# A change to a kernel

A Trainium2 kernel in raw Bass. Each change is traced through the code before it is run; then its result is given, and at the end why.

## The inputs

From the reference program:

~~~python
kernel_name = 'mk_conv_seq_d1_conv_nhwc128_r2_e515cf'
_drawn_inputs = setup_inputs
def setup_inputs(seed: int=0):
    np.random.seed(seed)
    _w = jnp.asarray
    def _rec_inputs():
        import jax
        import jax.numpy as jnp
        _gk = jax.random.key(seed)
        x = -0.0002928 + 1 * jax.random.normal(jax.random.fold_in(_gk, 1), (8, 32, 32, 64), jnp.float32)
        return x
    x = _rec_inputs()
    def _L0_conv_setup():
        import jax, jax.numpy as jnp
        import numpy as np
        GROUPS = 8
        EPS = 1e-05
        def group_norm(x, gamma, beta):
            B, H, W, C = x.shape
            g = GROUPS
            xg = x.reshape(B, H, W, g, C // g)
            mean = jnp.mean(xg, axis=(1, 2, 4), keepdims=True)
            var = jnp.var(xg, axis=(1, 2, 4), keepdims=True)
            xg = (xg - mean) / jnp.sqrt(var + EPS)
            return gamma * xg.reshape(B, H, W, C) + beta
        key = jax.random.key(seed)
        ks = jax.random.split(key, 6)
        B, H, W, C = (8, 32, 32, 64)
        s = 1.0 / np.sqrt(C)
        return {'x': jax.random.normal(ks[0], (B, H, W, C), jnp.float32), 'gamma': jnp.ones((C,), jnp.float32), 'beta': jnp.zeros((C,), jnp.float32), 'wq': jax.random.normal(ks[1], (C, C), jnp.float32) * s, 'bq': jnp.zeros((C,), jnp.float32), 'wk': jax.random.normal(ks[2], (C, C), jnp.float32) * s, 'bk': jnp.zeros((C,), jnp.float32), 'wv': jax.random.normal(ks[3], (C, C), jnp.float32) * s, 'bv': jnp.zeros((C,), jnp.float32), 'wp': jax.random.normal(ks[4], (C, C), jnp.float32) * s, 'bp': jnp.zeros((C,), jnp.float32)}
    _L0_conv_all = _L0_conv_setup()
    _L0_conv_in = {k: v for k, v in _L0_conv_all.items() if k in ('gamma', 'beta', 'wq', 'bq', 'wk', 'bk', 'wv', 'bv', 'wp', 'bp')}
    del _L0_conv_all
    return {'x': x, 'L0_conv_gamma': _L0_conv_in['gamma'], 'L0_conv_beta': _L0_conv_in['beta'], 'L0_conv_wq': _L0_conv_in['wq'], 'L0_conv_bq': _L0_conv_in['bq'], 'L0_conv_wk': _L0_conv_in['wk'], 'L0_conv_bk': _L0_conv_in['bk'], 'L0_conv_wv': _L0_conv_in['wv'], 'L0_conv_bv': _L0_conv_in['bv'], 'L0_conv_wp': _L0_conv_in['wp'], 'L0_conv_bp': _L0_conv_in['bp']}
def setup_inputs(seed=0):
    import zlib
    import numpy as np
    out = dict(_drawn_inputs(seed))
    spreads = {'L0_conv_gamma': (1.0, 0.2),
     'L0_conv_beta': (0.0, 0.1),
     'L0_conv_bq': (0.0, 0.562),
     'L0_conv_bk': (0.0, 0.8),
     'L0_conv_bv': (0.0, 0.1),
     'L0_conv_bp': (0.0, 0.1)}
    factors = {}
    for name, (base, spread) in spreads.items():
        noise = np.random.default_rng([zlib.crc32(name.encode()), seed]).standard_normal(out[name].shape)
        drawn = base * np.exp(spread * noise) if base else spread * noise
        out[name] = jnp.asarray(drawn.astype(out[name].dtype))
    for name, factor in factors.items():
        out[name] = (out[name] * factor).astype(out[name].dtype)
    return out
~~~

## The kernel

This version passes the check below. Parts that the changes do not touch are left out, as marked.

~~~python
import numpy as np
import concourse.bass as bass
from concourse import mybir
from contextlib import ExitStack
def attention_block(nc, x, bp, beta, packed_in, x_turned, out):
    fp32 = mybir.dt.float32
    fp32r = mybir.dt.float32r
    ALU = mybir.AluOpType
    ACT = mybir.ActivationFunctionType
    AX = mybir.AxisListType
    BATCH, HEIGHT, WIDTH, C = x.shape
    PIXELS = HEIGHT * WIDTH
    P = 128
    T = PIXELS // P
    HALF = PIXELS // 2
    PAIRS = T // 2
    DEN_TILES = 4
    ROWS = P // DEN_TILES
    SCALE = float(C) ** -0.5
    EPS = 1e-5
    RING = 3
    SUMS = T - 1
    DMA = 16
    COLUMNS = 5
    CONSTS = 2 * P + COLUMNS
    x_nat = x.rearrange("b h w c -> b (h w) c").rearrange("b (p t) c -> b p (t c)", p=P)
    out_nat = out.rearrange("b h w c -> b (h w) c").rearrange("b (p t) c -> b p (t c)", p=P)
    def in_all_partitions(v):
        return v.rearrange("(o c) -> o c", o=1).to_broadcast([P, C])
    ctx = ExitStack()
    with ctx:
        def sb(name, shape, dt=fp32):
            return ctx.enter_context(nc.sbuf_tensor(name, shape, dt))
        def ps(name, shape):
            return ctx.enter_context(nc.psum_tensor(name, shape, fp32))
        def sem(name):
            return ctx.enter_context(nc.semaphore(name))
        packed = sb("packed", [P, packed_in.shape[1]])
        identity = packed[:, 0:P]
# ... lines 40 to 42 left out
        wk2 = packed[:, CONSTS + P:CONSTS + 2 * P]
        w_v_turned = packed[0:C, CONSTS + 2 * P:CONSTS + 2 * P + C]
        w_p = packed[0:C, CONSTS + 2 * P + C:CONSTS + 3 * P]
        minus_identity = sb("minus_identity", [P, P])
        w_vp = sb("w_vp", [P, P])
        w_vp_s = [sb(f"w_vp_s{u}", [P, P]) for u in range(2)]
        ones = sb("ones", [P, P])
        minus_ones = sb("minus_ones", [P, P])
        guard = sb("guard", [P, P], fp32r)
# ... lines 52 to 59 left out
        x_T = [sb(f"x_T{z}", [P, HALF]) for z in range(BATCH)]
# ... lines 61 to 63 left out
        minus_mean = sb("minus_mean", [P, BATCH])
# ... lines 65 to 67 left out
        gain_col = sb("gain_col", [P, BATCH])
        chunk_max = sb("chunk_max", [P, BATCH, T])
# ... lines 70 to 72 left out
        xn = [sb(f"xn{u}", [P, HALF]) for u in range(2)]
# ... lines 74 to 89 left out
        scores = [ps(f"scores{u}", [P, PIXELS]) for u in range(2)]
        wide = ps("wide", [P, PIXELS])
        attn = ps("attn", [P, HALF])
        misc = ps("misc", [P, HALF])
        consts_loaded = sem("consts_loaded")
# ... lines 95 to 103 left out
        guard_done = sem("guard_done")
        half_done = sem("half_done")
        zeros_done = sem("zeros_done")
        rows_cleared = sem("rows_cleared")
        minus_identity_done = sem("minus_identity_done")
        biases_made = sem("biases_made")
        bias_qk_done = sem("bias_qk_done")
        w_vp_done = sem("w_vp_done")
# ... lines 112 to 115 left out
        sum_T_done = sem("sum_T_done")
        mean_made = sem("mean_made")
        first_mean_done = sem("first_mean_done")
        mean_done = sem("mean_done")
        squares_done = sem("squares_done")
        var_made = sem("var_made")
        var_eps_done = sem("var_eps_done")
# ... lines 123 to 128 left out
        xn_done = sem("xn_done")
        first_mean_row_made = sem("first_mean_row_made")
        rows_made = sem("rows_made")
        centred_done = sem("centred_done")
        scaled_done = sem("scaled_done")
        residual_done = sem("residual_done")
# ... lines 135 to 143 left out
        keys_done = sem("keys_done")
# ... lines 145 to 150 left out
        max_done = sem("max_done")
        maxT_made = sem("maxT_made")
        maxT_copied = sem("maxT_copied")
        scores_made = sem("scores_made")
# ... lines 155 to 169 left out
        def pixels(ap):
            return ap.rearrange("p (t c) -> p t c", t=T)
        def per_channel(ap):
            return ap.unsqueeze(1).to_broadcast([P, T, C])
        def exists(b):
            return b < BATCH
        def flip_of(b, i):
            return (i + 1) % 2 if b == 0 else i % 2
        def last_outcome(tt):
            return scores[tt // 2][:, tt % 2 * HALF:tt % 2 * HALF + P]
        MEAN_ROW = slice(2 * P, 2 * P + C)
        GAIN_ROW = slice(2 * P + C, 3 * P)
        FIRST_GAIN_ROW = slice(3 * P, 3 * P + C)
        BIAS_ROW = slice(3 * P + C, 4 * P)
        LAST = BATCH - 1
# ... lines 185 to 187 left out
            def load_turned(z):
                sp.dma_start(x_T[z][:, :], x_turned[z]).then_inc(xT_loaded[z], DMA)
            def load_x(z):
                sp.dma_start(values[z][:, :], x_nat[z]).then_inc(x_loaded[z], DMA)
            def place_max(p):
                sp.wait_ge(maxT_copied, p)
                if p <= 2:
                    sp.wait_ge(rows_cleared, 2)
                else:
                    sp.wait_ge(scores_made, T * (p - 1))
                for row in (0, C):
                    sp.dma_start(max_rows[p % 2][row:row + 1, :].bitcast(fp32).rearrange("o (t q) -> o t q", t=T),
                                 max_T[p % 2][:, :].bitcast(fp32)).then_inc(max_placed[p % 2], DMA)
            def store(b):
                sp.wait_ge(y_done, b + 1)
                sp.dma_start(out_nat[b], y_out[b % 2][:, :]).then_inc(y_stored[b % 2], DMA)
# ... lines 204 to 229 left out
        def _(pool):
            def rstd_of(z):
                pool.wait_ge(var_eps_done, z + 1)
                nc.gpsimd.tensor_tensor(rstd[:, z:z + 1], var_eps[:, z:z + 1], minus_half[:, :],
                                        ALU.pow).then_inc(rstd_done, 1)
            def first_steps(s):
                pool.wait_ge(keys_done, s + 1)
                nc.gpsimd.tensor_tensor(step[s][:, :], keys[s][:, P:HALF], keys[s][:, 0:HALF - P],
                                        ALU.subtract).then_inc(first_step_done, 1)
            def split_first(s):
                if s == 0:
                    pool.wait_ge(k_first_hi_done, 1)
                    pool.wait_ge(keys_done, 1)
                else:
                    pool.wait_ge(k_hi_done, s)
                if s >= RING:
                    pool.wait_ge(scores_made, T * (s - RING + 1))
                nc.gpsimd.tensor_tensor(first_lo[s % RING][:, :], keys[s % 2][:, 0:P],
                                        k_hi[s % RING][:, 0:P].bitcast(fp32), ALU.subtract).then_inc(first_lo_done, 1)
            def split_step(s):
                pool.wait_ge(step_hi_done, s + 1)
                nc.gpsimd.tensor_tensor(step_lo[s % RING][:, :], step[s % 2][:, :],
                                        step_hi[s % RING][:, :].bitcast(fp32), ALU.subtract).then_inc(step_lo_done, 1)
            def sum_probs(b, i):
                if i == 1:
                    pool.wait_ge(exp_done, T * b + 2)
                    if b >= 2:
                        pool.wait_ge(den_made, b - 1)
                    so_far = probs[0]
                else:
                    pool.wait_ge(exp_done, T * b + i + 1)
                    pool.wait_ge(sum_done, SUMS * b + i - 1)
                    so_far = prob_sum[b % 2]
                nc.gpsimd.tensor_tensor(prob_sum[b % 2][:, :], so_far[:, :], probs[i][:, :],
                                        ALU.add).then_inc(sum_done, 1)
# ... lines 265 to 268 left out
            rstd_of(0)
            pool.wait_ge(rows_loaded, 2 * DMA)
            nc.gpsimd.tensor_tensor(beta_bp[:, :], beta_all[:, :], bp_all[:, :], ALU.add).then_inc(beta_bp_done, 1)
            rstd_of(1)
            first_steps(0)
            split_first(0)
            for x_half in range(2):
                half = slice(x_half * HALF, (x_half + 1) * HALF)
                pool.wait_ge(q_first_done, x_half + 1)
                nc.gpsimd.tensor_tensor(q_lo[0][:, half], q_first[:, half], q_hi[0][:, half].bitcast(fp32),
                                        ALU.subtract).then_inc(q_first_lo_done, 1)
            split_step(0)
            first_steps(1)
            split_first(1)
            split_step(1)
            for b in range(LAST):
                s, z = b + 2, b + 3
                for i in range(1, T):
                    sum_probs(b, i)
                    if b == 0 and i == 1:
                        rstd_of(2)
                if exists(z):
                    rstd_of(z)
                if exists(s):
# ... lines 293 to 295 left out
        def _(act):
            def sum_turned(z):
                act.wait_ge(xT_loaded[z], DMA)
                if z > 1:
                    act.wait_ge(sum_T_done, z - 1)
                nc.scalar.activation(unused[0][:, :], x_T[z][:, :], ACT.Copy,
                                     accum_out=sum_T[:, z:z + 1]).then_inc(sum_T_done, 1)
            def copy_mean(z):
                act.wait_ge(mean_made, z + 1)
                if z == 3:
                    act.wait_ge(var_eps_done, z)
                if z > 3:
                    act.wait_ge(den_made, z - 3)
                nc.scalar.copy(minus_mean[:, z:z + 1], misc[:, 2 * P:2 * P + 1]).then_inc(mean_done, 1)
            def sum_squares(z):
                if z < 2:
                    act.wait_ge(first_mean_done, z + 1)
                else:
                    act.wait_ge(mean_done, z - 1)
                if z > 0:
                    act.wait_ge(squares_done, z)
                nc.scalar.activation(unused[1][:, :], x_T[z][:, :], ACT.Square, bias=minus_mean[:, z:z + 1],
                                     accum_out=square_sum[:, z:z + 1]).then_inc(squares_done, 1)
            def gain_of(s):
                act.wait_ge(rstd_done, s + 1)
                nc.scalar.activation(gain_col[:, s:s + 1], rstd[:, s:s + 1], ACT.Identity,
                                     scale=gamma_col).then_inc(gain_done, 1)
            def round_q(s, x_half, made_in):
                half = slice(x_half * HALF, (x_half + 1) * HALF)
                if x_half == 0:
                    act.wait_ge(q_made, s + 1)
                nc.scalar.activation(q_hi[s % RING][:, half], made_in, ACT.Identity,
                                     bias=bias_q[:, 0:1]).then_inc(q_hi_done, 1)
            def copy_keys(s, made_in):
                act.wait_ge(k_made, s + 1)
                if s == 0:
                    act.wait_ge(k_first_hi_done, 1)
                if s >= 2:
                    act.wait_ge(first_lo_done, s - 1)
                nc.scalar.activation(keys[s % 2][:, :], made_in, ACT.Identity,
                                     bias=bias_k[:, 0:1]).then_inc(keys_done, 1)
            def round_k(s):
                act.wait_ge(keys_done, s + 1)
                nc.scalar.copy(k_hi[s % RING][:, :], keys[s % 2][:, :]).then_inc(k_hi_done, 1)
            def round_step(s):
                if s < 2:
                    act.wait_ge(first_step_done, s + 1)
                else:
                    act.wait_ge(step_done, s - 1)
                nc.scalar.copy(step_hi[s % RING][:, :], step[s % 2][:, :]).then_inc(step_hi_done, 1)
            def exp_tile(b, i):
                act.wait_ge(scores_made, T * b + i + 1)
                if b > 0:
                    act.wait_ge(pv_done, T * (b - 1) + i + 1)
                    act.wait_ge(sum_done, SUMS * (b - 1) + max(i, 1))
                nc.scalar.activation(probs[i][:, :], scores[flip_of(b, i)][:, :], ACT.Exp,
                                     scale=SCALE).then_inc(exp_done, 1)
            def copy_attn(b):
                act.wait_ge(pv_done, T * b + T)
                if b >= 2:
                    act.wait_ge(y_made, b - 1)
                nc.scalar.copy(attn_T[b % 2][:, :], attn[:, :]).then_inc(attn_copied, 1)
            def copy_den(b, made_in):
                act.wait_ge(den_made, b + 1)
                if b >= 2:
                    act.wait_ge(den_turned, b - 1)
                nc.scalar.copy(den_rows[b % 2][:, :], made_in[:, 0:PIXELS // DEN_TILES]).then_inc(den_copied, 1)
            def scale_w_vp(b):
                if b >= 2:
                    act.wait_ge(y_made, b - 1)
                if b == 0:
                    act.wait_ge(first_gain_done, 1)
                else:
                    act.wait_ge(gain_done, b)
                nc.scalar.activation(w_vp_s[b % 2][:, :], w_vp[:, :], ACT.Identity,
                                     scale=gain_col[:, b:b + 1]).then_inc(w_vp_s_done, 1)
            act.wait_ge(ones_done, 1)
            nc.scalar.activation(table_use[:, :], ones[:, 0:1], ACT.Exp)
            act.wait_ge(consts_loaded, DMA)
            nc.scalar.activation(minus_identity[:, :], identity, ACT.Identity, scale=-1.0).then_inc(minus_identity_done, 1)
            sum_squares(0)
            sum_turned(1)
            act.wait_ge(biases_made, 1)
            act.wait_ge(zeros_done, 1)
            for rows in (slice(0, C), slice(C, P)):
                nc.scalar.copy(w_vp[rows, rows], wide[rows, 0:C]).then_inc(w_vp_done, 1)
            sum_squares(1)
            act.wait_ge(q_made, 1)
# ... lines 384 to 391 left out
            for x_half in range(2):
                half = slice(x_half * HALF, (x_half + 1) * HALF)
                act.wait_ge(q_hi_done, x_half + 1)
                nc.scalar.activation(q_first[:, half], scores[1][:, half], ACT.Identity,
                                     bias=bias_q[:, 0:1]).then_inc(q_first_done, 1)
            act.wait_ge(first_mean_done, 2)
            nc.scalar.activation(centred_T[:, :], x_T[1][:, :], ACT.Identity,
                                 bias=minus_mean[:, 1:2]).then_inc(centred_T_done, 1)
            act.wait_ge(centred_T_done, 1)
            act.wait_ge(gain_done, 1)
            nc.scalar.activation(xn[1][:, :], centred_T[:, :], ACT.Identity,
                                 scale=gain_col[:, 1:2]).then_inc(second_xn_done, 1)
            round_step(0)
            sum_turned(2)
            copy_keys(1, attn[:, :])
            round_k(1)
            copy_mean(2)
            round_q(1, 0, attn[:, :])
            round_q(1, 1, misc[:, :])
            round_step(1)
            for b in range(BATCH):
                s, z = b + 2, b + 3
                if b > 0:
                    copy_attn(b - 1)
                exp_tile(b, 0)
                if b == 0:
                    sum_squares(2)
                exp_tile(b, 1)
                if exists(z):
                    sum_turned(z)
                exp_tile(b, 2)
                if b > 0 and exists(s):
                    gain_of(s)
                exp_tile(b, 3)
                if exists(z):
                    copy_mean(z)
                if b == LAST:
                    scale_w_vp(b - 1)
                if b > 0:
                    copy_den(b - 1, misc)
                exp_tile(b, 4)
                if b == 0:
                    gain_of(s)
                if exists(z):
                    sum_squares(z)
                exp_tile(b, 5)
                if 0 < b < LAST:
                    scale_w_vp(b - 1)
# ... lines 440 to 461 left out
        def _(dve):
            def add_eps(z, minus_variance):
                dve.wait_ge(var_made, z + 1)
                if z >= 3:
                    dve.wait_ge(maxT_made, z - 2)
                nc.vector.tensor_scalar(var_eps[:, z:z + 1], minus_variance, -1.0, EPS, ALU.mult,
                                        ALU.add).then_inc(var_eps_done, 1)
            def normalise(s):
                dve.wait_ge(gain_done, s)
                dve.wait_ge(mean_done, s - 1)
                dve.wait_ge(q_made, s - 1)
                dve.wait_ge(k_made, s - 1)
                nc.vector.tensor_scalar(xn[s % 2][:, :], x_T[s][:, :], minus_mean[:, s:s + 1], gain_col[:, s:s + 1],
                                        ALU.add, ALU.mult).then_inc(xn_done, 1)
            def centre(s):
                dve.wait_ge(x_loaded[s], DMA)
                if s == 0:
                    dve.wait_ge(first_mean_row_made, 1)
                else:
                    dve.wait_ge(rows_made, s)
                    if s >= 2:
                        dve.wait_ge(den_turned, s - 1)
                nc.vector.tensor_tensor(pixels(values[s][:, :]), pixels(values[s][:, :]), per_channel(misc[:, MEAN_ROW]),
                                        ALU.add).then_inc(centred_done, 1)
            def scale(s):
                dve.wait_ge(rows_made, max(s, 1))
                dve.wait_ge(centred_done, s + 1)
                gain_row = misc[:, FIRST_GAIN_ROW if s == 0 else GAIN_ROW]
                nc.vector.tensor_tensor(pixels(residual[s][:, :]), pixels(values[s][:, :]), per_channel(gain_row),
                                        ALU.mult).then_inc(scaled_done, 1)
            def add_bias(s):
                dve.wait_ge(scaled_done, s + 1)
                nc.vector.tensor_tensor(pixels(residual[s][:, :]), pixels(residual[s][:, :]),
                                        per_channel(misc[:, BIAS_ROW]), ALU.add).then_inc(residual_done, 1)
            def split_q(s, x_half, made_in):
                half = slice(x_half * HALF, (x_half + 1) * HALF)
                dve.wait_ge(q_hi_done, 2 * s + x_half + 1)
                nc.vector.scalar_tensor_tensor(q_lo[s % RING][:, half], made_in, bias_q[:, 0:1],
                                               q_hi[s % RING][:, half].bitcast(fp32), ALU.add,
                                               ALU.subtract).then_inc(q_lo_done, 1)
            def key_steps(s):
                dve.wait_ge(keys_done, s + 1)
                dve.wait_ge(step_lo_done, s - 1)
                nc.vector.scalar_tensor_tensor(step[s % 2][:, :], scores[0][:, P:HALF], bias_k[:, 0:1],
                                               keys[s % 2][:, 0:HALF - P], ALU.add,
                                               ALU.subtract).then_inc(step_done, 1)
            def reduce_chunk(p, j, made_in):
                if not exists(p):
                    return
                dve.wait_ge(chunk_made, T * p + j + 1)
                nc.vector.reduce_max(chunk_max[:, p, j:j + 1], made_in[:, :], AX.X).then_inc(max_done, 1)
            def copy_maxT(p):
                dve.wait_ge(maxT_made, p)
                if p >= 3:
                    dve.wait_ge(max_placed[p % 2], 2 * DMA * ((p - 1) // 2))
                nc.vector.tensor_copy(max_T[p % 2][:, :], misc[0:T, 0:P]).then_inc(maxT_copied, 1)
            def invert(b, made_in):
                dve.wait_ge(den_turned, b + 1)
                turned = made_in[:, 0:2 * P:ROWS].rearrange("p (k a c) -> p k a c", k=2, a=2)
                nc.vector.reciprocal(inv_den[:, b, :].rearrange("p (c k a) -> p k a c", c=2, k=2),
                                     turned).then_inc(inv_done, 1)
            def divide(b):
                dve.wait_ge(y_made, b + 1)
                dve.wait_ge(inv_done, b + 1)
                nc.vector.tensor_tensor(pixels(misc[:, :]), pixels(misc[:, :]),
                                        inv_den[:, b, :].unsqueeze(2).to_broadcast([P, T, C]),
                                        ALU.mult).then_inc(y_mul_done, 1)
            def finish(b):
                dve.wait_ge(y_mul_done, b + 1)
                dve.wait_ge(residual_done, b + 1)
                if b >= 2:
                    dve.wait_ge(y_stored[b % 2], DMA * (b // 2))
                nc.vector.tensor_tensor(y_out[b % 2][:, :], misc[:, :], residual[b][:, :],
                                        ALU.add).then_inc(y_done, 1)
            def sum_last(b, i):
                if i == 1:
                    dve.wait_ge(exp_done, T * b + 2)
                    dve.wait_ge(den_made, b - 1)
                    so_far = probs[0]
                else:
                    dve.wait_ge(exp_done, T * b + i + 1)
                    dve.wait_ge(last_sum_done, i - 1)
                    so_far = prob_sum[b % 2]
                nc.vector.tensor_tensor(prob_sum[b % 2][:, :], so_far[:, :], probs[i][:, :],
                                        ALU.add).then_inc(last_sum_done, 1)
# ... lines 547 to 581 left out
            for b in range(LAST):
# ... lines 583 to 588 left out
                    finish(b - 2)
                reduce_chunk(p, 1, wide)
                reduce_chunk(p, 2, wide)
                if b == 0:
                    add_eps(2, misc[:, 2 * P + 1:2 * P + 2])
                elif exists(s):
                    normalise(s)
                reduce_chunk(p, 3, wide)
                reduce_chunk(p, 4, wide)
                if b == 0:
                    normalise(s)
                if b > 0:
                    invert(b - 1, misc)
                centre(p)
                if b == 0:
                    scale(0)
                reduce_chunk(p, 5, wide)
                if b == 0:
                    add_bias(0)
                scale(p)
                reduce_chunk(p, 6, wide)
                add_bias(p)
                reduce_chunk(p, 7, wide)
                if exists(z):
                    add_eps(z, misc[:, 2 * P:2 * P + 1])
# ... lines 614 to 642 left out
        def _(pe):
            def column_halves():
                return slice(0, C), slice(C, P)
            def group_mean(z, to):
                for cols in column_halves():
                    product = nc.tensor.matmul(to[cols, :], minus_mean_of_group[:, cols], sum_T[:, z:z + 1], start=True,
                                               stop=True)
                product.then_inc(mean_made, 1)
            def group_variance(z, to):
                for cols in column_halves():
                    product = nc.tensor.matmul(to[cols, :], minus_mean_of_group[:, cols], square_sum[:, z:z + 1],
                                               start=True, stop=True)
                product.then_inc(var_made, 1)
            def in_row(col, to):
                return nc.tensor.matmul(to, col.to_broadcast([C, P]), identity[0:C, 0:C], start=True, stop=True)
            def rows_of(p):
                if p == 1:
                    in_row(gain_col[0:C, 0:1], misc[:, FIRST_GAIN_ROW])
                in_row(minus_mean[0:C, p:p + 1], misc[:, MEAN_ROW])
                in_row(gain_col[0:C, p:p + 1], misc[:, GAIN_ROW])
                nc.tensor.matmul(misc[:, BIAS_ROW], identity[0:C, 0:1].to_broadcast([C, P]), bias_out[0:C, :], start=True,
                                 stop=True).then_inc(rows_made, 1)
            def project_k(s, to):
                for cols in column_halves():
                    product = nc.tensor.matmul(to[cols, :], wk2[:, cols], xn[s % 2][:, :], start=True, stop=True)
                product.then_inc(k_made, 1)
            def project_q(s, to):
                for x_half in range(2):
                    rows = slice(x_half * C, (x_half + 1) * C)
                    product = nc.tensor.matmul(to[x_half], wq2[rows, :], xn[s % 2][rows, :], start=True, stop=True)
                product.then_inc(q_made, 1)
            def max_chunk(p, j, to):
                chunk = slice(j * P, (j + 1) * P)
                for r in range(2):
                    rows, half = slice(r * C, (r + 1) * C), slice(r * HALF, (r + 1) * HALF)
                    product = nc.tensor.matmul(to[:, half], q_hi[p % RING][rows, chunk], k_hi[p % RING][rows, :],
                                               start=True, stop=True)
                product.then_inc(chunk_made, 1)
            def next_max_chunk(p, j):
                if not exists(p):
                    return
                if j == 0:
                    pe.wait_ge(q_hi_done, 2 * p + 2)
                    pe.wait_ge(k_hi_done, p)
                pe.wait_ge(max_done, T * p + j)
                max_chunk(p, j, wide)
            def transpose_max(p):
                pe.wait_ge(max_done, T * p + T)
                nc.tensor.matmul(misc[0:T, 0:P], chunk_max[:, p, :], identity, start=True,
                                 stop=True).then_inc(maxT_made, 1)
            def score_terms(b, i, terms, final):
                tt, flip = i // 2, flip_of(b, i)
                u = b % RING
                for x_half, r, term in [(x, x ^ flip, term) for term in terms for x in range(2)]:
                    rows, half = slice(r * C, (r + 1) * C), slice(x_half * HALF, (x_half + 1) * HALF)
                    queries = (q_hi[u], q_hi[u], q_lo[u], max_rows[b % 2])[term]
                    if tt == 0:
                        weights = (k_hi[u][rows, 0:P], first_lo[u][rows, :], k_hi[u][rows, 0:P], guard[rows, :])[term]
                    else:
                        tile = slice((tt - 1) * P, tt * P)
                        weights = (step_hi[u][rows, tile], step_lo[u][rows, tile], step_hi[u][rows, tile])[term]
                    product = nc.tensor.matmul(scores[flip][:, half], weights, queries[rows, half],
                                               start=(tt == 0 and term == 0), stop=(final and term == terms[-1]),
                                               skip_group_check=True)
                if final:
                    product.then_inc(scores_made, 1)
            def subtract_first_max(i, chunks):
                for j in chunks:
                    pe.wait_ge(max_done, j + 1)
                    product = nc.tensor.matmul(scores[flip_of(0, i)][:, j * P:(j + 1) * P],
                                               chunk_max[:, 0, j:j + 1].to_broadcast([P, P]), minus_identity[:, :],
                                               start=False, stop=(j == T - 1), skip_group_check=True)
                    if j == T - 1:
                        product.then_inc(scores_made, 1)
            def buffer_free(b, i):
                p = b + 1
                if i >= 2:
                    pe.wait_ge(exp_done, T * b + i - 1)
                elif b == 1:
                    pe.wait_ge(exp_done, T)
                else:
                    pe.wait_ge(exp_done, T * b + i - 1)
                if i == 0 and exists(p):
                    pe.wait_ge(keys_done, p + 1)
                    pe.wait_ge(step_done, p - 1)
                if i == 1 and exists(p):
                    pe.wait_ge(q_lo_done, 2 * p)
            def start_tile(b, i):
                if i == 0:
                    pe.wait_ge(first_lo_done, b + 1)
                    pe.wait_ge(q_lo_done, 2 * b)
                buffer_free(b, i)
                score_terms(b, i, (0, 1, 2), False)
            def subtract_max(b, i):
                if i == 0:
                    if b == 1:
                        pe.wait_ge(guard_done, 1)
                    pe.wait_ge(max_placed[b % 2], 2 * DMA * ((b + 1) // 2))
                score_terms(b, i, (3,), True)
            def next_tile(b, i):
                if i == 2:
                    pe.wait_ge(step_lo_done, b + 1)
                buffer_free(b, i)
                score_terms(b, i, (0, 1, 2), True)
            def weigh_values(b, i):
                tt, flip = i // 2, flip_of(b, i)
                pe.wait_ge(exp_done, T * b + i + 1)
                if i == 0:
                    pe.wait_ge(centred_done, b + 1)
                    if b > 0:
                        pe.wait_ge(attn_copied, b)
                    else:
                        pe.wait_ge(q_lo_done, 1)
                for x_half in range(2):
                    t = 2 * tt + (x_half ^ flip)
                    product = nc.tensor.matmul(attn[x_half * C:(x_half + 1) * C, :], values[b][:, t * C:(t + 1) * C],
                                               probs[i][:, x_half * HALF:(x_half + 1) * HALF], start=(i == 0),
                                               stop=(i == T - 1), skip_group_check=True)
                product.then_inc(pv_done, 1)
            def denominators(b, term, to):
                n = PIXELS // DEN_TILES
                for g in range(DEN_TILES):
                    product = nc.tensor.matmul(to[g * ROWS:(g + 1) * ROWS, 0:n], ones[:, 0:ROWS],
                                               term[:, g * n:(g + 1) * n], start=True, stop=True)
                product.then_inc(den_made, 1)
            def turn_denominators(b, to):
                pe.wait_ge(den_copied, b + 1)
                for k in range(2):
                    turned = nc.tensor.transpose(to[:, k * P:(k + 1) * P], den_rows[b % 2][:, k * P:(k + 1) * P], identity)
                turned.then_inc(den_turned, 1)
            def project_outcome(b):
                pe.wait_ge(attn_copied, b + 1)
                pe.wait_ge(w_vp_s_done, b + 1)
                for tt in range(PAIRS):
                    for cols in column_halves():
                        queries = slice(tt * P + cols.start, tt * P + cols.stop)
                        product = nc.tensor.matmul(misc[cols, tt * P:(tt + 1) * P], attn_T[b % 2][:, queries],
                                                   w_vp_s[b % 2][:, :], start=True, stop=True)
                product.then_inc(y_made, 1)
            def keep_warm(to, products):
                for _ in range(products):
                    nc.tensor.matmul(to[:, 0:P], ones[:, :], ones[:, :], start=True, stop=True)
            pe.wait_ge(ones_done, 1)
            keep_warm(scores[1], 6)
            pe.wait_ge(consts_loaded, DMA)
            pe.wait_ge(first_sum_done, 1)
            group_mean(0, attn[:, 0:1])
            keep_warm(scores[1], 1)
            pe.wait_ge(first_mean_done, 1)
            in_row(minus_mean[0:C, 0:1], misc[:, MEAN_ROW]).then_inc(first_mean_row_made, 1)
            keep_warm(scores[1], 1)
            pe.wait_ge(squares_done, 1)
            group_variance(0, attn[:, 1:2])
            pe.wait_ge(weights_loaded, DMA)
            for rows in column_halves():
                nc.tensor.matmul(wide[rows, 0:C], w_v_turned, w_p, start=True, stop=True)
            nc.tensor.matmul(wide[:, HALF:HALF + 1], wq2[0:C, :], beta_col[0:C, :], start=True, stop=True)
            nc.tensor.matmul(wide[:, HALF + 1:HALF + 2], wk2, beta_col, start=True, stop=True).then_inc(biases_made, 1)
            pe.wait_ge(sum_T_done, 1)
            group_mean(1, wide[:, HALF + 2:HALF + 3])
            pe.wait_ge(w_vp_done, 2)
            nc.tensor.matmul(wide[:, P:P + C], beta_col[0:C, :].to_broadcast([C, P]), w_vp[0:C, 0:C], start=True, stop=False)
            nc.tensor.matmul(wide[:, P:P + C], bv_col[0:C, :].to_broadcast([C, P]), w_p, start=False,
                             stop=True).then_inc(bias_out_made, 1)
            pe.wait_ge(var_eps_done, 1)
            pe.wait_ge(first_xn_done, 1)
            project_k(0, attn[:, :])
            project_q(0, (scores[1][:, 0:HALF], scores[1][:, HALF:PIXELS]))
            pe.wait_ge(first_mean_done, 2)
            pe.wait_ge(bias_qk_done, 2)
            pe.wait_ge(squares_done, 2)
            group_variance(1, wide[:, HALF + 3:HALF + 4])
            pe.wait_ge(q_chunk_done, 1)
# ... lines 816 to 827 left out
            max_chunk(0, 4, scores[0])
            pe.wait_ge(max_done, 4)
            max_chunk(0, 5, wide)
            pe.wait_ge(second_xn_done, 1)
            pe.wait_ge(keys_done, 1)
            project_k(1, attn[:, :])
            pe.wait_ge(max_done, 5)
            max_chunk(0, 6, scores[0])
            pe.wait_ge(q_first_done, 2)
            pe.wait_ge(q_first_lo_done, 2)
            pe.wait_ge(first_lo_done, 1)
            score_terms(0, 0, (0, 1, 2), False)
            pe.wait_ge(sum_T_done, 2)
            pe.wait_ge(centred_done, 1)
            group_mean(2, misc[:, 2 * P:2 * P + 1])
            pe.wait_ge(max_done, 6)
            max_chunk(0, 7, wide)
            pe.wait_ge(keys_done, 2)
            pe.wait_ge(mean_done, 1)
            project_q(1, (attn[:, :], misc[:, :]))
            pe.wait_ge(minus_identity_done, 1)
            subtract_first_max(0, range(0, 8))
            score_terms(0, 1, (0, 1, 2), False)
            next_max_chunk(1, 0)
            subtract_first_max(1, range(0, 8))
            for b in range(LAST):
                p, s, z = b + 1, b + 2, b + 3
                if b > 0:
# ... lines 856 to 867 left out
                elif b == 1:
                    pe.wait_ge(var_eps_done, 4)
                    pe.wait_ge(maxT_copied, 1)
                else:
                    pe.wait_ge(y_done, b - 1)
                if exists(z):
                    pe.wait_ge(sum_T_done, z)
                    group_mean(z, misc[:, 2 * P:2 * P + 1])
                if b == 0:
                    pe.wait_ge(squares_done, 3)
                    group_variance(2, misc[:, 2 * P + 1:2 * P + 2])
                if b > 0:
                    pe.wait_ge(sum_done, SUMS * b)
                    denominators(b - 1, prob_sum[(b - 1) % 2], misc)
# ... lines 882 to 885 left out
                if exists(z):
                    pe.wait_ge(mean_done, z - 1)
                if b == 0:
                    pe.wait_ge(bias_out_done, 1)
                    pe.wait_ge(var_eps_done, 3)
                else:
                    pe.wait_ge(den_copied, b)
                pe.wait_ge(gain_done, p)
                rows_of(p)
                if b > 0:
                    turn_denominators(b - 1, misc)
                weigh_values(b, 2)
                weigh_values(b, 3)
# ... lines 899 to 905 left out
                if exists(s):
                    pe.wait_ge(xn_done, s - 1)
                    pe.wait_ge(exp_done, T * b + T)
                    project_q(s, (scores[1][:, 0:HALF], scores[1][:, HALF:PIXELS]))
                    project_k(s, scores[0][:, 0:HALF])
                if p == LAST:
                    start_tile(p, 0)
                    start_tile(p, 1)
                pe.wait_ge(residual_done, p + 1)
                if b > 0:
                    pe.wait_ge(inv_done, b)
                if exists(z):
                    pe.wait_ge(squares_done, z + 1)
                    group_variance(z, misc[:, 2 * P:2 * P + 1])
                transpose_max(p)
# ... lines 921 to 962 left out
def kernel(**inputs):
# ... lines 964 to 970 left out
    identity = _np.eye(2 * channels, dtype=_np.float32)
# ... lines 972 to 987 left out
    for name in ("x", "bp", "beta", "packed", "x_turned"):
        arrays[f"in_{name}_dram"] = of[name]
        args.append(nc.dram_tensor(f"in_{name}_dram", of[name].shape, _mybir.dt.from_np(of[name].dtype),
                                   kind="ExternalInput").ap())
    shape = of["x"].shape
    out = nc.dram_tensor("out_0_dram", shape, _mybir.dt.float32, kind="ExternalOutput").ap()
# ... lines 994 to 997 left out
~~~

## The check

Each version is built for the chip and then run in the instruction-level simulator with its race detector on. The run must end, and the outputs must be finite and agree with the reference within bounds. A version can fail by a data race, a semaphore race, a deadlock, NaN or inf, wrong values, a read of memory that it has not written, or a refusal by the build. The simulator fills memory that was never written with NaN and refuses most reads of bytes that still belong to an earlier tile.

## Change 1, to the kernel above

~~~diff
--- before.py
+++ after.py
@@ -43,7 +43,7 @@
         wk2 = packed[:, CONSTS + P:CONSTS + 2 * P]
         w_v_turned = packed[0:C, CONSTS + 2 * P:CONSTS + 2 * P + C]
         w_p = packed[0:C, CONSTS + 2 * P + C:CONSTS + 3 * P]
-        minus_identity = sb("minus_identity", [P, P])
+        diag_max = sb("diag_max", [P, PIXELS], fp32r)
         w_vp = sb("w_vp", [P, P])
         w_vp_s = [sb(f"w_vp_s{u}", [P, P]) for u in range(2)]
         ones = sb("ones", [P, P])
@@ -105,7 +105,8 @@
         half_done = sem("half_done")
         zeros_done = sem("zeros_done")
         rows_cleared = sem("rows_cleared")
-        minus_identity_done = sem("minus_identity_done")
+        diag_done = sem("diag_done")
+        last_diag_done = sem("last_diag_done")
         biases_made = sem("biases_made")
         bias_qk_done = sem("bias_qk_done")
         w_vp_done = sem("w_vp_done")
@@ -173,6 +174,8 @@
             return ap.unsqueeze(1).to_broadcast([P, T, C])
         def exists(b):
             return b < BATCH
+        def residuals_up_to(b):
+            return (2, 1)[b] if b < 2 else b + 1
         def flip_of(b, i):
             return (i + 1) % 2 if b == 0 else i % 2
         def last_outcome(tt):
@@ -277,15 +280,20 @@
                 pool.wait_ge(q_first_done, x_half + 1)
                 nc.gpsimd.tensor_tensor(q_lo[0][:, half], q_first[:, half], q_hi[0][:, half].bitcast(fp32),
                                         ALU.subtract).then_inc(q_first_lo_done, 1)
+            for j in range(T - 1):
+                pool.wait_ge(max_done, j + 1)
+                nc.gpsimd.tensor_tensor(diag_max[:, j * P:(j + 1) * P], identity,
+                                        chunk_max[:, 0, j:j + 1].to_broadcast([P, P]), ALU.mult).then_inc(diag_done, 1)
             split_step(0)
             first_steps(1)
             split_first(1)
-            split_step(1)
             for b in range(LAST):
                 s, z = b + 2, b + 3
                 for i in range(1, T):
                     sum_probs(b, i)
                     if b == 0 and i == 1:
+                        split_step(1)
+                    if b == 0 and i == 2:
                         rstd_of(2)
                 if exists(z):
                     rstd_of(z)
@@ -301,12 +309,11 @@
                 nc.scalar.activation(unused[0][:, :], x_T[z][:, :], ACT.Copy,
                                      accum_out=sum_T[:, z:z + 1]).then_inc(sum_T_done, 1)
             def copy_mean(z):
-                act.wait_ge(mean_made, z + 1)
-                if z == 3:
-                    act.wait_ge(var_eps_done, z)
+                act.wait_ge(mean_made, max(z, 3) + 1)
                 if z > 3:
                     act.wait_ge(den_made, z - 3)
-                nc.scalar.copy(minus_mean[:, z:z + 1], misc[:, 2 * P:2 * P + 1]).then_inc(mean_done, 1)
+                at = 2 * P + (1 if z == 2 else 0)
+                nc.scalar.copy(minus_mean[:, z:z + 1], misc[:, at:at + 1]).then_inc(mean_done, 1)
             def sum_squares(z):
                 if z < 2:
                     act.wait_ge(first_mean_done, z + 1)
@@ -371,8 +378,6 @@
                                      scale=gain_col[:, b:b + 1]).then_inc(w_vp_s_done, 1)
             act.wait_ge(ones_done, 1)
             nc.scalar.activation(table_use[:, :], ones[:, 0:1], ACT.Exp)
-            act.wait_ge(consts_loaded, DMA)
-            nc.scalar.activation(minus_identity[:, :], identity, ACT.Identity, scale=-1.0).then_inc(minus_identity_done, 1)
             sum_squares(0)
             sum_turned(1)
             act.wait_ge(biases_made, 1)
@@ -405,24 +410,29 @@
             sum_turned(2)
             copy_keys(1, attn[:, :])
             round_k(1)
-            copy_mean(2)
             round_q(1, 0, attn[:, :])
             round_q(1, 1, misc[:, :])
-            round_step(1)
+            act.wait_ge(consts_loaded, DMA)
+            act.wait_ge(max_done, T)
+            nc.scalar.activation(diag_max[:, HALF + 3 * P:PIXELS], identity, ACT.Identity,
+                                 scale=chunk_max[:, 0, T - 1:T]).then_inc(last_diag_done, 1)
             for b in range(BATCH):
                 s, z = b + 2, b + 3
                 if b > 0:
                     copy_attn(b - 1)
                 exp_tile(b, 0)
+                exp_tile(b, 1)
                 if b == 0:
-                    sum_squares(2)
-                exp_tile(b, 1)
+                    round_step(1)
                 if exists(z):
                     sum_turned(z)
                 exp_tile(b, 2)
                 if b > 0 and exists(s):
                     gain_of(s)
                 exp_tile(b, 3)
+                if b == 0:
+                    copy_mean(2)
+                    sum_squares(2)
                 if exists(z):
                     copy_mean(z)
                 if b == LAST:
@@ -430,10 +440,10 @@
                 if b > 0:
                     copy_den(b - 1, misc)
                 exp_tile(b, 4)
+                if exists(z):
+                    sum_squares(z)
                 if b == 0:
                     gain_of(s)
-                if exists(z):
-                    sum_squares(z)
                 exp_tile(b, 5)
                 if 0 < b < LAST:
                     scale_w_vp(b - 1)
@@ -471,8 +481,9 @@
                 dve.wait_ge(mean_done, s - 1)
                 dve.wait_ge(q_made, s - 1)
                 dve.wait_ge(k_made, s - 1)
-                nc.vector.tensor_scalar(xn[s % 2][:, :], x_T[s][:, :], minus_mean[:, s:s + 1], gain_col[:, s:s + 1],
-                                        ALU.add, ALU.mult).then_inc(xn_done, 1)
+                nc.vector.scalar_tensor_tensor(xn[s % 2][:, :], x_T[s][:, :], minus_mean[:, s:s + 1],
+                                               gain_col[:, s:s + 1].to_broadcast([P, HALF]), ALU.add,
+                                               ALU.mult).then_inc(xn_done, 1)
             def centre(s):
                 dve.wait_ge(x_loaded[s], DMA)
                 if s == 0:
@@ -484,13 +495,13 @@
                 nc.vector.tensor_tensor(pixels(values[s][:, :]), pixels(values[s][:, :]), per_channel(misc[:, MEAN_ROW]),
                                         ALU.add).then_inc(centred_done, 1)
             def scale(s):
-                dve.wait_ge(rows_made, max(s, 1))
+                dve.wait_ge(rows_made, 2 if s == 0 else s)
                 dve.wait_ge(centred_done, s + 1)
                 gain_row = misc[:, FIRST_GAIN_ROW if s == 0 else GAIN_ROW]
                 nc.vector.tensor_tensor(pixels(residual[s][:, :]), pixels(values[s][:, :]), per_channel(gain_row),
                                         ALU.mult).then_inc(scaled_done, 1)
             def add_bias(s):
-                dve.wait_ge(scaled_done, s + 1)
+                dve.wait_ge(scaled_done, residuals_up_to(s))
                 nc.vector.tensor_tensor(pixels(residual[s][:, :]), pixels(residual[s][:, :]),
                                         per_channel(misc[:, BIAS_ROW]), ALU.add).then_inc(residual_done, 1)
             def split_q(s, x_half, made_in):
@@ -528,7 +539,7 @@
                                         ALU.mult).then_inc(y_mul_done, 1)
             def finish(b):
                 dve.wait_ge(y_mul_done, b + 1)
-                dve.wait_ge(residual_done, b + 1)
+                dve.wait_ge(residual_done, residuals_up_to(b))
                 if b >= 2:
                     dve.wait_ge(y_stored[b % 2], DMA * (b // 2))
                 nc.vector.tensor_tensor(y_out[b % 2][:, :], misc[:, :], residual[b][:, :],
@@ -589,24 +600,24 @@
                     finish(b - 2)
                 reduce_chunk(p, 1, wide)
                 reduce_chunk(p, 2, wide)
-                if b == 0:
-                    add_eps(2, misc[:, 2 * P + 1:2 * P + 2])
-                elif exists(s):
+                if b > 0 and exists(s):
                     normalise(s)
                 reduce_chunk(p, 3, wide)
                 reduce_chunk(p, 4, wide)
                 if b == 0:
-                    normalise(s)
+                    add_eps(2, misc[:, 0:1])
                 if b > 0:
                     invert(b - 1, misc)
                 centre(p)
-                if b == 0:
+                if b == 1:
                     scale(0)
                 reduce_chunk(p, 5, wide)
-                if b == 0:
+                if b == 1:
                     add_bias(0)
                 scale(p)
                 reduce_chunk(p, 6, wide)
+                if b == 0:
+                    normalise(s)
                 add_bias(p)
                 reduce_chunk(p, 7, wide)
                 if exists(z):
@@ -656,7 +667,7 @@
             def in_row(col, to):
                 return nc.tensor.matmul(to, col.to_broadcast([C, P]), identity[0:C, 0:C], start=True, stop=True)
             def rows_of(p):
-                if p == 1:
+                if p == 2:
                     in_row(gain_col[0:C, 0:1], misc[:, FIRST_GAIN_ROW])
                 in_row(minus_mean[0:C, p:p + 1], misc[:, MEAN_ROW])
                 in_row(gain_col[0:C, p:p + 1], misc[:, GAIN_ROW])
@@ -706,14 +717,12 @@
                                                skip_group_check=True)
                 if final:
                     product.then_inc(scores_made, 1)
-            def subtract_first_max(i, chunks):
-                for j in chunks:
-                    pe.wait_ge(max_done, j + 1)
-                    product = nc.tensor.matmul(scores[flip_of(0, i)][:, j * P:(j + 1) * P],
-                                               chunk_max[:, 0, j:j + 1].to_broadcast([P, P]), minus_identity[:, :],
-                                               start=False, stop=(j == T - 1), skip_group_check=True)
-                    if j == T - 1:
-                        product.then_inc(scores_made, 1)
+            def subtract_first_max(i, h):
+                half = slice(h * HALF, (h + 1) * HALF)
+                product = nc.tensor.matmul(scores[flip_of(0, i)][:, half], guard[:, :], diag_max[:, half], start=False,
+                                           stop=True, skip_group_check=True)
+                if h == 1:
+                    product.then_inc(scores_made, 1)
             def buffer_free(b, i):
                 p = b + 1
                 if i >= 2:
@@ -783,14 +792,11 @@
                 for _ in range(products):
                     nc.tensor.matmul(to[:, 0:P], ones[:, :], ones[:, :], start=True, stop=True)
             pe.wait_ge(ones_done, 1)
-            keep_warm(scores[1], 6)
+            keep_warm(scores[1], 8)
             pe.wait_ge(consts_loaded, DMA)
             pe.wait_ge(first_sum_done, 1)
             group_mean(0, attn[:, 0:1])
-            keep_warm(scores[1], 1)
-            pe.wait_ge(first_mean_done, 1)
-            in_row(minus_mean[0:C, 0:1], misc[:, MEAN_ROW]).then_inc(first_mean_row_made, 1)
-            keep_warm(scores[1], 1)
+            keep_warm(scores[1], 4)
             pe.wait_ge(squares_done, 1)
             group_variance(0, attn[:, 1:2])
             pe.wait_ge(weights_loaded, DMA)
@@ -804,6 +810,8 @@
             nc.tensor.matmul(wide[:, P:P + C], beta_col[0:C, :].to_broadcast([C, P]), w_vp[0:C, 0:C], start=True, stop=False)
             nc.tensor.matmul(wide[:, P:P + C], bv_col[0:C, :].to_broadcast([C, P]), w_p, start=False,
                              stop=True).then_inc(bias_out_made, 1)
+            in_row(minus_mean[0:C, 0:1], misc[:, MEAN_ROW]).then_inc(first_mean_row_made, 1)
+            keep_warm(scores[1], 1)
             pe.wait_ge(var_eps_done, 1)
             pe.wait_ge(first_xn_done, 1)
             project_k(0, attn[:, :])
@@ -837,19 +845,22 @@
             pe.wait_ge(q_first_lo_done, 2)
             pe.wait_ge(first_lo_done, 1)
             score_terms(0, 0, (0, 1, 2), False)
-            pe.wait_ge(sum_T_done, 2)
+            pe.wait_ge(keys_done, 2)
             pe.wait_ge(centred_done, 1)
-            group_mean(2, misc[:, 2 * P:2 * P + 1])
+            project_q(1, (attn[:, :], misc[:, :]))
             pe.wait_ge(max_done, 6)
             max_chunk(0, 7, wide)
-            pe.wait_ge(keys_done, 2)
-            pe.wait_ge(mean_done, 1)
-            project_q(1, (attn[:, :], misc[:, :]))
-            pe.wait_ge(minus_identity_done, 1)
-            subtract_first_max(0, range(0, 8))
+            pe.wait_ge(guard_done, 1)
+            pe.wait_ge(diag_done, PAIRS)
+            subtract_first_max(0, 0)
+            pe.wait_ge(max_done, 7)
             score_terms(0, 1, (0, 1, 2), False)
+            subtract_first_max(1, 0)
+            pe.wait_ge(diag_done, T - 1)
+            pe.wait_ge(last_diag_done, 1)
+            subtract_first_max(0, 1)
             next_max_chunk(1, 0)
-            subtract_first_max(1, range(0, 8))
+            subtract_first_max(1, 1)
             for b in range(LAST):
                 p, s, z = b + 1, b + 2, b + 3
                 if b > 0:
@@ -870,12 +881,12 @@
                     pe.wait_ge(maxT_copied, 1)
                 else:
                     pe.wait_ge(y_done, b - 1)
+                if b == 0:
+                    pe.wait_ge(sum_T_done, 2)
+                    group_mean(2, misc[:, 2 * P + 1:2 * P + 2])
                 if exists(z):
                     pe.wait_ge(sum_T_done, z)
                     group_mean(z, misc[:, 2 * P:2 * P + 1])
-                if b == 0:
-                    pe.wait_ge(squares_done, 3)
-                    group_variance(2, misc[:, 2 * P + 1:2 * P + 2])
                 if b > 0:
                     pe.wait_ge(sum_done, SUMS * b)
                     denominators(b - 1, prob_sum[(b - 1) % 2], misc)
@@ -887,11 +898,13 @@
                     pe.wait_ge(mean_done, z - 1)
                 if b == 0:
                     pe.wait_ge(bias_out_done, 1)
-                    pe.wait_ge(var_eps_done, 3)
                 else:
                     pe.wait_ge(den_copied, b)
                 pe.wait_ge(gain_done, p)
                 rows_of(p)
+                if b == 0:
+                    pe.wait_ge(squares_done, 3)
+                    group_variance(2, misc[:, 0:1])
                 if b > 0:
                     turn_denominators(b - 1, misc)
                 weigh_values(b, 2)
@@ -911,7 +924,7 @@
                 if p == LAST:
                     start_tile(p, 0)
                     start_tile(p, 1)
-                pe.wait_ge(residual_done, p + 1)
+                pe.wait_ge(residual_done, residuals_up_to(p))
                 if b > 0:
                     pe.wait_ge(inv_done, b)
                 if exists(z):
~~~

### Trace

1. Hunks, in order.
 - `minus_identity` becomes `diag_max` [P, PIXELS] fp32r, with semaphores `diag_done` and `last_diag_done`.
 - `residuals_up_to` renumbers residuals.
 - Pool builds seven diagonal blocks; `split_step(1)` and `rstd_of(2)` move later.
 - `copy_mean` changes its waits and its column (2P+1 for z=2). ACT loses its early `consts_loaded` wait, moves `copy_mean(2)`, `round_step(1)`, `sum_squares(2)`, and makes the eighth block.
 - `normalise` becomes `scalar_tensor_tensor`.
 - `scale(0)`/`add_bias(0)` move to b=1; `add_eps(2)` reads `misc[:, 0:1]`; `normalise(2)` moves after chunk 6.
 - FIRST_GAIN_ROW is made in `rows_of(2)`.
 - `subtract_first_max` becomes one 512-column matmul per half with `guard`.
 - PE prologue: the first mean row is made later, `project_q(1)` goes before chunk 7.
 - Loop b=0: `group_mean(2)` is added, `group_variance(2)` goes after `rows_of(1)`.

2. Does the new subtraction compute the same thing? Pool writes columns jP..jP+127 as `identity` times `chunk_max[:, 0, j]`, j=0..6. ACT writes `HALF + 3 * P:PIXELS` = 896..1023, which is j=7. The matmul gives, for column n of chunk j, the sum over k of guard[k,m]·diag[k,n], which is guard[n,m]·max[n]. All 128 rows of `guard` are now used, where `score_terms` term 3 pairs them with max rows non-zero only at 0 and C. The fill of `guard` is left out (lines 52 to 59 only declare neighbours), so a constant in all rows is not visible. Its [P, P] shape and the tile `minus_ones` fit a full -1 fill. Rounding to fp32r shifts a whole query column by a constant, which softmax cancels. One half is 512 fp32, one bank.

3. Is every diagonal block finished before it is read? Half 0 (chunks 0..3) follows `pe.wait_ge(diag_done, PAIRS)`, with PAIRS=4. Half 1 follows `diag_done` 7 and `last_diag_done` 1. Pool's block j waits `max_done` j+1, and ACT's waits `max_done` 8. `identity` on Pool is covered because `max_done` follows a PE chain that began with `consts_loaded`. Closed.

4. Can `score_terms(0, 1)` overwrite an unread chunk? flip_of(0,1)=0, so it writes `scores[0]`, last holding chunk 6. `pe.wait_ge(max_done, 7)` covers its reduction. `subtract_first_max(0, ...)` writes `scores[1]`, started by `score_terms(0, 0)`. `next_max_chunk(1, 0)` waits `max_done` 8 before `wide`. The pending halves keep their started banks. Closed.

5. ACT drops the early `consts_loaded` wait. Which packed columns does it read before the new one? `gain_of` reads `gamma_col` after `rstd_done`, which follows `var_eps`, then `var_made`, then the PE after its own `pe.wait_ge(consts_loaded, DMA)`. The `sum_squares(0)` mean follows `first_mean_done` through the PE too. Ordered transitively.

6. PE drops `first_mean_done` 1 before the first mean row. The row is now issued after `squares_done` 1, and `sum_squares(0)` itself waited `first_mean_done` 1. That also orders the DVE read of `attn[:, 0:1]` before `group_variance(0, attn[:, 1:2])`. `centre(0)` still waits `first_mean_row_made`. The in-row matmul waits on `w_vp_done` 2 and `sum_T_done` 1, the first an ACT event needing `biases_made` and `zeros_done`; the printed lines make neither depend on `centre(0)`, though the `zeros_done` producer is left out.

7. `project_q(1)` writes `attn` and `misc` sooner. `keys_done` 2 means `copy_keys(1)` has read `attn`; `centred_done` 1 means `centre(0)` has read `misc`. `xn[1]` was awaited by `second_xn_done`. No mean sits in `misc` now, so the dropped `mean_done` 1 guards nothing. Closed.

8. Means in b=0. `group_mean(2)` makes `mean_made` 3 at column 257, `group_mean(3)` makes 4 at column 256. `copy_mean(2)` and `copy_mean(3)` both wait 4; for z=4 the wait is 5. No PE write to this bank remains between: PE then waits `mean_done` 2 before `rows_of(1)`. `group_mean(3)` needs `sum_T_done` 3, and `sum_turned(3)` precedes `copy_mean(2)` on ACT, after `exp_tile(0, 1)`. The guard on earlier `misc` readers at b=0 is partly left out; `group_mean(3)` already wrote this bank there.

9. Does `group_variance(2, misc[:, 0:1])` collide with a DVE read? `rows_made` becomes 1 just before it, which would let `centre(1)` read `misc` while PE writes the same bank. The Trainium skill's PSUM page makes that an error for any two engines on one bank and quadrant. In DVE order, however, `add_eps(2, misc[:, 0:1])` comes before `centre(p)` and waits `var_made` 3, which is that very product. Strict FIFO on VectorE holds `centre(1)` behind it. The preceding reduces read `wide`. Its `start=True` clears bits, not the rows' data, as that page also states. ACT's last read there is covered by `mean_done` 2. PE next writes `misc` after `residual_done` 1. Closed.

10. Can that chain deadlock? `squares_done` 3 needs `sum_squares(2)`, after exp 3 and `copy_mean(2)`, both satisfiable before. `add_eps(2)` sits after reduce of chunk 4; `gain_of(2)` follows exp 4 and needs `rstd_of(2)`, after `sum_probs(0, 2)` on Pool, which needs `exp_done` 3 and `split_step(1)`, itself fed by `round_step(1)` after exp 1. `normalise(2)` follows chunk 6; project 2 waits `xn_done` 1. No chunk is printed between project 2 and `transpose_max`, so chunks 1..7 are issued earlier, in partly left-out lines. The old order held chunk 5's reduce behind `gain_of(2)`; the new one holds it behind variance 2. No cycle shows.

11. Residual counts. b=0: `scale(1)` gives `scaled_done` 1, `add_bias(1)` waits 1, `residual_done` 1; PE waits residuals_up_to(1)=1. b=1: `scale(0)` waits `rows_made` 2, gives 2; `add_bias(0)` waits 2, gives 2; `scale(2)` and `add_bias(2)` give 3; PE waits 3. b=6: p=7, waits 8. `finish(0)` waits 2, `finish(1)` waits 1. FIRST_GAIN_ROW, columns 384..447, is made in `rows_of(2)`, clear of denominators in 0..255. Consistent.

12. Operands. `normalise` has an fp32 per-partition scalar and a stride-0 [P, 512] tensor, legal shapes with inputs from partition 0. GpSimd touches only SBUF. Both matmul operands are fp32r tiles. `diag_max` adds 3.5 KiB per partition; the total cannot be formed.

13. `guard_done` is now awaited before the first exps instead of at b=1. Its producer is left out; a producer after an exp of batch 0 would hang, but nothing printed suggests that. Its wait at b=1 remains harmless.

14. Forecast: no printed line yields a fault. The riskiest access is variance 2 in the bank of the fresh rows, closed by `add_eps(2)` ahead of `centre(1)` on DVE. The residual doubt is the unseen fill and position of `guard`. A pass is expected.

Verdict before the run: it passes the check (chance of passing: 86 in 100).

### Result

The version passed the check.

## Why change 1 passed

A near version deadlocked:

~~~text
DeadlockException: Deadlock detected!
simulate(): machine quiescent with 13 timeline(s) still parked — deadlock:
  Core 0: DVE waits for an instruction of its own.
  Core 0: DVE is stuck at I-921 (TensorTensor, kernel.py:503): scaled_done (Sem156) is 1 and must be >= 2. DVE I-959 (TensorTensor, kernel.py:499) would add 1, but comes 21 instructions after this wait, on the same engine; 6 more instructions would add to it.
  Core 0: ACT is stuck at I-441 (TensorCopy, kernel.py:350): step_done (Sem169) is 0 and must be >= 1. DVE I-933 (TensorScalarPtr, kernel.py:514) would add 1, but comes 7 instructions after I-921, where DVE is stuck; 5 more instructions would add to it.
[cut]
~~~

From that version to this one:

~~~diff
--- before.py
+++ after.py
@@ -175,4 +175,6 @@
         def exists(b):
             return b < BATCH
+        def residuals_up_to(b):
+            return (2, 1)[b] if b < 2 else b + 1
         def flip_of(b, i):
             return (i + 1) % 2 if b == 0 else i % 2
@@ -500,5 +502,5 @@
                                         ALU.mult).then_inc(scaled_done, 1)
             def add_bias(s):
-                dve.wait_ge(scaled_done, s + 1)
+                dve.wait_ge(scaled_done, residuals_up_to(s))
                 nc.vector.tensor_tensor(pixels(residual[s][:, :]), pixels(residual[s][:, :]),
                                         per_channel(misc[:, BIAS_ROW]), ALU.add).then_inc(residual_done, 1)
@@ -538,5 +540,5 @@
             def finish(b):
                 dve.wait_ge(y_mul_done, b + 1)
-                dve.wait_ge(residual_done, b + 1)
+                dve.wait_ge(residual_done, residuals_up_to(b))
                 if b >= 2:
                     dve.wait_ge(y_stored[b % 2], DMA * (b // 2))
@@ -923,5 +925,5 @@
                     start_tile(p, 0)
                     start_tile(p, 1)
-                pe.wait_ge(residual_done, p + 1)
+                pe.wait_ge(residual_done, residuals_up_to(p))
                 if b > 0:
                     pe.wait_ge(inv_done, b)
~~~

Moving `scale(0)` and `add_bias(0)` from trip b=0 to b=1 swaps the order in which the residuals are made: batch 1 first, batch 0 second. Every count on `scaled_done` and `residual_done` must follow that order.

`return (2, 1)[b] if b < 2 else b + 1` does so. In trip 0, `scale(1)` raises `scaled_done` to 1 and `add_bias(1)` waits for 1. In trip 1, `scale(0)` raises it to 2 and `add_bias(0)` waits for 2; `scale(2)` then gives 3. `finish` and the PE wait before `transpose_max` use the same numbering on `residual_done`.

The near version kept `dve.wait_ge(scaled_done, s + 1)`. Its `add_bias(1)` therefore waited for 2 while only `scale(1)` had run. The message shows this: DVE is stuck at I-921 with `scaled_done` 1, needing 2, and the next increment, I-959, comes 21 instructions later on the same engine. ACT then waits for `step_done`, whose DVE instruction I-933 also stands behind I-921.

The deciding rule comes from the code and the message: a wait cannot be met only by increments queued after it on the same in-order engine.

On a chip. No chip run of this version is shown, and a pass in the simulator leaves that open.

The trace in hindsight. Step 11 decided it: its counts of 1, 2 and 3 on `scaled_done` match the order in which DVE issues the residuals, and the near version's message confirms the risk. Step 9 also rightly closed the `misc` read through `add_eps(2)`.

Steps 2 and 13 rested on the left-out fill of `guard` and the place of `guard_done`; steps 6, 8 and 10 on the left-out `zeros_done` producer, `misc` guard and chunk order. The pass settles these for the simulator only. Step 14 named the variance bank as the riskiest access, while the near version's run points at the residual counts.

To carry over. When a change reorders the work on an engine across loop trips, recount every cumulative semaphore threshold that indexes that work by batch number, on the engine itself and on each other engine that waits.
